# A change to a kernel

A Trainium2 kernel in raw Bass. Each change is traced through the code before it is run; then its result is given, and at the end why.

## The inputs

From the reference program:

~~~python
kernel_name = 'mk_flamingo_gated_d1_seqx_r2_5f55a1'
~~~

The reference program's inputs, by name, type and shape:

~~~text
x: float32 [8, 512, 512]
ctx_1024: float32 [8, 512, 512]
g_xattn: float32 [1]
g_ffn: float32 [1]
L0_xattn_wqg: float32 [512]
L0_xattn_bqg: float32 [512]
L0_xattn_wkg: float32 [512]
L0_xattn_bkg: float32 [512]
L0_xattn_wvg: float32 [512]
L0_xattn_bvg: float32 [512]
L0_xattn_wql: float32 [512]
L0_xattn_bql: float32 [512]
L0_xattn_wkl: float32 [512]
L0_xattn_bkl: float32 [512]
L0_xattn_wvl: float32 [512]
L0_xattn_bvl: float32 [512]
L0_xattn_wp: float32 [512]
L0_xattn_bp: float32 [512]
L0_ffn_w1: float32 [2048, 512]
L0_ffn_b1: float32 [2048]
L0_ffn_w2: float32 [512, 2048]
L0_ffn_b2: float32 [512]
~~~

## The kernel

This version passes the check below. Parts that the changes do not touch are left out, as marked.

~~~python
from contextlib import ExitStack
import concourse.bass as bass
from concourse import mybir
P = 128
F32 = mybir.dt.float32
BF16 = mybir.dt.bfloat16
ALU = mybir.AluOpType
ACT = mybir.ActivationFunctionType
AX = mybir.AxisListType
EPS = 1e-5
QP = 127.0
MIN_RANGE = 1e-6
MAGIC = 12582912.0
def gated_xattn_ffn(nc, x, ctx, ctxT, gates, cols, turned, b2, rows, blocks, w1T, w2T, out):
    B, N, D = x.shape
    HID = w1T.shape[1]
    NH = D // P
    NT = N // P
    KH = HID // P
    T = B * NT
    SCALE = float(D) ** -0.5
    PIECES = 8
    PW = NH * HID // PIECES
    SLOTS = 3
    CH = 4
    CW = KH // CH * N
    SPILLED = B - SLOTS
    MAXIMA = B * CH - 2 + 2 * KH // CH
    HEAD = P + 1
    assert (B, N, D, HID) == (8, 512, 512, 2048)
    x_v = x.rearrange("b (p i) d -> b p i d", i=NT)
    ctx_v = ctx.rearrange("b (p i) d -> b p i d", i=NT)
    out_v = out.rearrange("b (p i) d -> b p i d", i=NT)
    w1_v = w1T.rearrange("(k p) (a n) -> p k a n", p=P, a=PIECES // NH)
    w2_v = w2T.rearrange("(q k p) n -> q p k n", p=P, q=PIECES)
    spill = nc.dram_tensor("spilled_hidden", (SPILLED * CH, P, CW), F32, kind="Internal").ap()
    with ExitStack() as es:
        def sb(name, shape, dt):
            return es.enter_context(nc.sbuf_tensor(name, shape, dt))
        def sem(name):
            return es.enter_context(nc.semaphore(name))
        X = sb("X", [P, B, NT, D], F32)
        w1q = sb("w1q", [P, NH * HID], BF16)
        w2q = sb("w2q", [P, KH * D], BF16)
        ring = sb("ring", [P, SLOTS * CH, CW], F32)
        mid = sb("mid", [P, 3072], F32)
        ident = sb("ident", [P, P], F32)
        identb = sb("identb", [P, P], BF16)
        colv = sb("colv", [P, 9 * NH + KH], F32)
        tg = sb("tg", [P, 2], F32)
        st = sb("st", [P, NT, 6], F32)
        mv = sb("mv", [P, NT, 2], F32)
        ve1 = sb("ve1", [P, NT], F32)
        nmean1 = sb("nmean1", [P, NT], F32)
        rstd1 = sb("rstd1", [P, NT], F32)
        nmr1 = sb("nmr1", [P, NT], F32)
        half = sb("half", [P, T], F32)
        acol = sb("acol", [P, 65], F32)
        wp2 = sb("wp2", [P, 2 * NH], F32)
        nb = sb("nb", [P, 2 * NH], F32)
        Z = sb("Z", [P, 2 * NH], F32)
        rZ = sb("rZ", [P, 2 * NH], F32)
        rw = sb("rw", [P, 2 * NH], F32)
        ve2 = sb("ve2", [P, T], F32)
        sums = sb("sums", [P, T], F32)
        nmean = sb("nmean", [P, T], F32)
        ssq = sb("ssq", [P, T], F32)
        mxd = sb("mxd", [P, T], F32)
        rstd = sb("rstd", [P, T], F32)
        hmax = sb("hmax", [P, MAXIMA], F32)
        bias1 = sb("bias1", [P, KH], F32)
        sc = sb("sc", [P, 24], F32)
        (W1MAX, W1ALL, SW1, ISW1, W2MAX, W2ALL, SW2, ISW2, XMAX, XALL, XROOT, SX, ISX, S1,
         HMAX, HALL, SH, ISH, S2, PHALF) = (sc[:, i:i + 1] for i in range(20))
        w1max, w2max4 = hmax[:, 0:4 * NH], hmax[:, 4 * NH:4 * NH + CH]
        flat = ring[:, :, :].rearrange("p c n -> p (c n)")
        place = [0]
        def cut(n):
            place[0] += n
            assert place[0] <= 2 * CH * CW
            return flat[:, place[0] - n:place[0]]
        k_sb = [cut(NT * NH * HEAD).rearrange("p (i h e) -> p i h e", i=NT, h=NH) for _ in range(2)]
        cT_sb = [cut(NT * D).rearrange("p (h i n) -> p h i n", h=NH, i=NT) for _ in range(2)]
        q_sb = [cut(NT * D).rearrange("p (i h d) -> p i h d", i=NT, h=NH) for _ in range(2)]
        sq_sb = cut(NT * D).rearrange("p (i d) -> p i d", i=NT)
        E_sb = cut(2 * D).rearrange("p (j e) -> p j e", e=P)
        sel = cut(64)
        L_sb = cut(P)
        first_row = cut(P)
        c_sb = cut(D)
        row_vectors = sq_sb[0:1, 0:3, :].rearrange("p i d -> p (i d)")
        ones = cut(P)
        w_stage = flat[:, 2 * CH * CW:]
        w2f = w2q[:, :].bitcast(F32)
        Tn_sb = w2f[:, 0:1024].rearrange("p (j e) -> p j e", e=P)
        W2o = w2f[:, 1024:2048].rearrange("p (j e) -> p j e", e=P)
        M_sb = [w2f[:, 2048 + 512 * m:2560 + 512 * m].rearrange("p (h e) -> p h e", h=NH) for m in range(2)]
        bvb = w2f[:, 3072:4096].rearrange("p (j r) -> p j r", r=P)
        Rh = mid[:, 0:512]
        rowc = mid[:, 512:1024]
        ksum = mid[:, 1024:1536].rearrange("p (h e) -> p h e", h=NH)
        bpt = mid[:, 1536:2048]
        S_sb = mid[:, 2048:3072].rearrange("p (j e) -> p j e", e=P)
        xqT = mid[:, :].bitcast(BF16).rearrange("p (s k n) -> p s k n", s=SLOTS, k=NH)
        b2t = mid[:, 0:512]
        hq = w1q[:, :].rearrange("p (c k n) -> p c k n", c=CH, n=N)
        WQ, BQ, WV, BV = \
            [[colv[:, (4 * g + c) * NH:(4 * g + c + 1) * NH] for g in range(2)] for c in range(4)]
        WP = colv[:, 8 * NH:9 * NH]
        B1 = colv[:, 9 * NH:9 * NH + KH]
        PS = es.enter_context(nc.psum_tensor("PS", [P, 8, 512], F32))
        psG = PS[:, 0:2, 0:2 * HEAD].rearrange("p a (h e) -> p a h e", h=2)
        psT = PS[:, 2:4, :].rearrange("p a (h e) -> p (a h) e", e=P)
        psR = PS[:, 4:6, :].rearrange("p a (h e) -> p (a h) e", e=P)
        psA = PS[0:64, 4, 0:P]
        psK = PS[0:64, 5, :]
        psC = PS[:, 7, :]
        OUT_BANK = [0, 1, 6, 7]
        def spread(bank):
            return PS[:, bank, 0:P]
        H_BANK = [0, 1, 2, 3, 6, 7]
        def hidden_bank(s, h):
            return H_BANK[(KH * s + h) % len(H_BANK)]
        assert KH * SLOTS % len(H_BANK) == 0
        psX = PS[:, 4:6, :].bitcast(BF16).rearrange("p a (k n) -> p (a k) n", n=N)
        cols_in, gates_in, rows_in, blocks_in, b2_in = (sem(n) for n in
            ("cols_in", "gates_in", "rows_in", "blocks_in", "b2_in"))
        spread_done, scaled = sem("spread_done"), sem("scaled")
        x_in = [sem(f"x_in{b}") for b in range(B)]
        k_in = [sem(f"k_in{s}") for s in range(2)]
        cT_in = [sem(f"cT_in{s}") for s in range(2)]
        first_in = sem("first_in")
        w1_in = [sem(f"w1_in{k}") for k in range(NH)]
        w2_in = [sem(f"w2_in{n}") for n in range(2)]
        zeroed = sem("zeroed")
        ident_ready = sem("ident_ready")
        ones_ready = sem("ones_ready")
        consts = sem("consts")
        tanh_ready = sem("tanh_ready")
        setup = sem("setup")
        bn_done, aggr_done, ln_step, nmr_done = (sem(n) for n in ("bn_done", "aggr_done", "ln_step", "nmr_done"))
        q_done, ks_step, g_done, sk_done, rh_done = (sem(n) for n in
            ("q_done", "ks_step", "g_done", "sk_done", "rh_done"))
        a_done, aT_done, L_done, r_done = (sem(n) for n in ("a_done", "aT_done", "L_done", "r_done"))
        gw_done, s_done, exp_done = (sem(n) for n in ("gw_done", "s_done", "exp_done"))
        rz_done, rw_done, en_done, t_done, tn_done, tl_done = (sem(n) for n in
            ("rz_done", "rw_done", "en_done", "t_done", "tn_done", "tl_done"))
        m_done, c_done, row_done = (sem(n) for n in ("m_done", "c_done", "row_done"))
        o_done, x2_done, nm_done, sq_done, mxd_done = (sem(n) for n in
            ("o_done", "x2_done", "nm_done", "sq_done", "mxd_done"))
        ve_done, last_ve, rstd_done = sem("ve_done"), sem("last_ve"), sem("rstd_done")
        w1_step, w1y_done, w1q_done = (sem(n) for n in ("w1_step", "w1y_done", "w1q_done"))
        w1_all, w2_all, x_all, h_all = (sem(n) for n in ("w1_all", "w2_all", "x_all", "h_all"))
        w2_step, w2y_done, w2q_done = (sem(n) for n in ("w2_step", "w2y_done", "w2q_done"))
        xs_step, xs_pow, scales = (sem(n) for n in ("xs_step", "xs_pow", "scales"))
        y_done, xq_done, xT_done, xqT_done = (sem(n) for n in ("y_done", "xq_done", "xT_done", "xqT_done"))
        h_done, gelu_done, hm_done = (sem(n) for n in ("h_done", "gelu_done", "hm_done"))
        spilled = [sem(f"spilled{s}") for s in range(SLOTS)]
        back_in = [[sem(f"back_in{s}_{c}") for c in range(CH)] for s in range(SLOTS)]
        hs_step, hscale = sem("hs_step"), sem("hscale")
        b2_done, xb_done, hy_done, hq_done = (sem(n) for n in ("b2_done", "xb_done", "hy_done", "hq_done"))
        hq_used = [sem(f"hq_used{c}") for c in range(CH - 1)]
        product_done = sem("product_done")
        out_done, stored = sem("out_done"), sem("stored")
        def loads(b):
            return 16 * (b // 2) + 16
        def wait(eng, semaphore, n):
            if n > 0:
                eng.wait_ge(semaphore, n)
        def groups(eng, body):
            for g in range(B):
                body(g, g % SLOTS, g // SLOTS, g == B - 1)
        def positions(eng, body):
            for p in range(B):
                body(p, (p + SPILLED) % B, (p + SPILLED) % SLOTS, p // SLOTS, p % 2)
        def out_parts(p, i):
            return [(0, D // 2), (D // 2, D // 2)] if isinstance(p, int) and (p, i) == (B - 1, NT - 1) else [(0, D)]
        block = es.enter_context(nc.Block())
        @block.sync
        def _(sp):
            def load_x(b):
                sp.dma_start(X[:, b, :, :], x_v[b]).then_inc(x_in[b], 16)
            def load_k(b):
                wait(sp, ks_step, 3 * (b - 1))
                wait(sp, g_done, b - 1)
                sp.dma_start(k_sb[b % 2][:, :, :, 0:P],
                             ctx_v[b].rearrange("p i (h e) -> p i h e", h=NH)).then_inc(k_in[b % 2], 16)
            def load_cT(b):
                wait(sp, o_done, 4 * (b - 1))
                sp.dma_start(cT_sb[b % 2], ctxT[b]).then_inc(cT_in[b % 2], 16)
            def load_w1(k):
                sp.dma_start(w_stage.rearrange("p (k a n) -> p k a n", k=NH, n=PW)[:, k], w1_v[:, k]).then_inc(w1_in[k], 16)
            def load_w2(q):
                sp.wait_ge(w1q_done, q + 1)
                sp.dma_start(w_stage[:, bass.ds(q * PW, PW)].rearrange("p (k n) -> p k n", n=D),
                             w2_v[q]).then_inc(w2_in[2 * q // PIECES], 16)
            sp.dma_start(X[:, 0, 0:2, :], x_v[0][:, 0:2, :]).then_inc(first_in, 16)
            sp.dma_start(X[:, 0, 2:4, :], x_v[0][:, 2:4, :]).then_inc(x_in[0], 16)
            load_k(0)
            load_x(1)
            load_k(1)
            load_x(2)
            load_cT(0)
            load_w1(0)
            load_k(2)
            load_x(3)
            load_cT(1)
            load_w1(1)
            for b in range(2, B):
                if b + 1 < B:
                    load_k(b + 1)
# ... lines 212 to 242 left out
        def _(pool):
# ... lines 244 to 247 left out
            nc.gpsimd.memset(sel, 0.0).then_inc(zeroed, 1)
            nc.gpsimd.memset(first_row, 0.0).then_inc(zeroed, 1)
            nc.gpsimd.memset(ones, 1.0).then_inc(ones_ready, 1)
            for s in range(2):
# ... lines 252 to 258 left out
            for h in range(NH):
                pool.wait_ge(consts, 5 + h)
                nc.gpsimd.memset(first_row[32 * h:32 * h + 1, :], 1.0).then_inc(consts, 1)
            def rstd_x(b):
                pool.wait_ge(aggr_done, 4 * b + 4)
                wait(pool, q_done, 4 * b)
                nc.gpsimd.tensor_scalar(ve1[:, :], mv[:, :, 1], EPS, 1.0, ALU.add, ALU.mult).then_inc(ln_step, 1)
                nc.gpsimd.tensor_scalar(nmean1[:, :], mv[:, :, 0], -1.0, 1.0, ALU.mult, ALU.mult).then_inc(ln_step, 1)
                pool.wait_ge(ln_step, 3 * b + 2)
                nc.gpsimd.tensor_tensor(rstd1[:, :], ve1[:, :], half[:, 0:NT], ALU.pow).then_inc(ln_step, 1)
                pool.wait_ge(ln_step, 3 * b + 3)
                nc.gpsimd.tensor_tensor(nmr1[:, :], nmean1[:, :], rstd1[:, :], ALU.mult).then_inc(nmr_done, 1)
            def key_sum(b):
                pool.wait_ge(k_in[b % 2], loads(b))
                wait(pool, sk_done, b)
                k = k_sb[b % 2]
                nc.gpsimd.tensor_tensor(ksum, k[:, 0, :, 0:P], k[:, 1, :, 0:P], ALU.add).then_inc(ks_step, 1)
                for i in range(2, NT):
                    pool.wait_ge(ks_step, 3 * b + i - 1)
                    nc.gpsimd.tensor_tensor(ksum, ksum, k[:, i, :, 0:P], ALU.add).then_inc(ks_step, 1)
            def weighted(b):
                pool.wait_ge(rz_done, b + 1)
                nc.gpsimd.tensor_tensor(rw[:, :], rZ[:, :], wp2[:, :], ALU.mult).then_inc(rw_done, 1)
                pool.wait_ge(rw_done, b + 1)
                for j in range(2 * NH):
                    nc.gpsimd.tensor_scalar(E_sb[:, j, :], E_sb[:, j, :], rw[:, j:j + 1], 1.0,
                                            ALU.mult, ALU.mult).then_inc(en_done, 1)
            def rstd_out(b):
                if b < B - 1:
                    pool.wait_ge(sq_done, 4 * b + 4)
                    nc.gpsimd.tensor_scalar(ve2[:, 4 * b:4 * b + 4], ssq[:, 4 * b:4 * b + 4], 1.0 / D, EPS,
                                            ALU.mult, ALU.add).then_inc(ve_done, 1)
                if b < B - 1:
                    pool.wait_ge(ve_done, b + 1)
                else:
                    pool.wait_ge(last_ve, 1)
                nc.gpsimd.tensor_tensor(rstd[:, 4 * b:4 * b + 4], ve2[:, 4 * b:4 * b + 4], half[:, 0:4],
                                        ALU.pow).then_inc(rstd_done, 1)
            def quantise_w1(q):
                pool.wait_ge(w1_step, 4 * NH + 4)
                w = w_stage[:, q * PW:q * PW + PW]
                nc.gpsimd.tensor_scalar(w, w, ISW1, MAGIC, ALU.mult, ALU.add).then_inc(w1y_done, 1)
                pool.wait_ge(w1y_done, q + 1)
                nc.gpsimd.tensor_scalar(w1q[:, q * PW:q * PW + PW], w, -MAGIC, 1.0, ALU.add, ALU.mult).then_inc(w1q_done, 1)
# ... lines 303 to 330 left out
        def _(act):
            act.dma_start(colv[:, :], cols).then_inc(cols_in, 16)
            act.dma_start(tg[:, :], gates.to_broadcast([P, 2])).then_inc(gates_in, 16)
            act.dma_start(row_vectors, rows).then_inc(rows_in, 16)
            act.dma_start(acol[:, :], turned).then_inc(blocks_in, 16)
            act.dma_start(rowc[0:64, :], blocks).then_inc(blocks_in, 16)
            act.wait_ge(gates_in, 16)
            nc.scalar.activation(tg[:, :], tg[:, :], ACT.Tanh).then_inc(tanh_ready, 1)
            def squares(b, tiles):
                out = q_sb[0].rearrange("p i h d -> p i (h d)") if b == B - 1 else sq_sb
                if b < B - 1:
                    wait(act, mxd_done, b)
                if b < B - 2:
                    act.wait_ge(x2_done, 4 * b + 4)
                    nc.scalar.activation(nmean[:, 4 * b:4 * b + 4], sums[:, 4 * b:4 * b + 4], ACT.Copy,
                                         scale=-1.0 / D).then_inc(nm_done, 4)
                for i in tiles:
                    t = 4 * b + i
                    if b >= B - 2:
                        act.wait_ge(x2_done, t + 1)
                        nc.scalar.activation(nmean[:, t:t + 1], sums[:, t:t + 1], ACT.Copy,
                                             scale=-1.0 / D).then_inc(nm_done, 1)
                    act.wait_ge(nm_done, t + 1)
                    nc.scalar.activation(out[:, i, :], X[:, b, i, :], ACT.Square, bias=nmean[:, t:t + 1],
                                         accum_out=ssq[:, t:t + 1]).then_inc(sq_done, 1)
            def weights_out(b):
                act.wait_ge(t_done, b + 1)
                wait(act, c_done, b)
                for g in range(2):
                    nc.scalar.activation(Tn_sb[:, NH * g:NH * g + NH, :], psT[:, NH * g:NH * g + NH, :],
                                         ACT.Copy).then_inc(tn_done, 1)
            def left_rows(b):
                act.wait_ge(aT_done, b + 1)
                wait(act, r_done, b)
                nc.scalar.activation(L_sb[0:64, :], psA, ACT.Copy).then_inc(L_done, 1)
            def local_out(b):
                wait(act, o_done, 4 * (b - 1))
                for h in range(NH):
                    nc.scalar.activation(M_sb[b % 2][:, h, :], psT[:, NH + h, :], ACT.Copy,
                                         scale=WV[1][:, h:h + 1]).then_inc(tl_done, 1)
            def normalise(b):
                act.wait_ge(nmr_done, b + 1)
                wait(act, g_done, b - 1)
                for i in range(NT):
                    nc.scalar.activation(q_sb[b % 2][:, i].rearrange("p h d -> p (h d)"), X[:, b, i, :], ACT.Identity,
                                         scale=rstd1[:, i:i + 1], bias=nmr1[:, i:i + 1]).then_inc(q_done, 1)
            def exponentials(b):
                wait(act, t_done, b)
                wait(act, rz_done, b)
                for j in range(2 * NH):
                    act.wait_ge(s_done, 8 * b + j + 1)
                    nc.scalar.activation(E_sb[:, j, :], S_sb[:, j, :], ACT.Exp, scale=-1.0, bias=nb[:, j:j + 1],
                                         accum_out=Z[:, j:j + 1]).then_inc(exp_done, 1)
            normalise(0)
            act.wait_ge(cols_in, 16)
            act.wait_ge(spread_done, 1)
            for g in range(2):
                for h in range(NH):
                    nc.scalar.activation(W2o[:, NH * g + h, :], PS[:, 2 + g, h * P:(h + 1) * P], ACT.Copy,
                                         scale=WQ[g][:, h:h + 1]).then_inc(scaled, 1)
            left_rows(0)
            normalise(1)
            exponentials(0)
            for g in range(2):
                nc.scalar.activation(bvb[:, NH * g:NH * g + NH, :],
                                     BV[g].rearrange("p (h r) -> p h r", r=1).to_broadcast([P, NH, P]),
                                     ACT.Copy).then_inc(scaled, 1)
            nc.scalar.activation(bpt, psC, ACT.Copy, scale=tg[:, 0:1]).then_inc(scaled, 1)
            for b in range(B):
                weights_out(b)
                if b + 1 < B:
                    left_rows(b + 1)
                local_out(b)
                if b + 2 < B:
                    normalise(b + 2)
                if b + 1 < B:
                    exponentials(b + 1)
                if b == B - 2:
                    squares(b, range(NT - 1))
                elif b == B - 1:
                    squares(b - 1, range(NT - 1, NT))
                    squares(b, range(NT))
                else:
                    squares(b, range(NT))
            nc.scalar.preload_act_table(ACT.Gelu)
            act.wait_ge(t_done, B)
            act.wait_ge(scales, 1)
            def group(g, s, turn, last):
                act.wait_ge(spilled[s], 16 * CH * turn + 1)
                for h in range(KH):
                    c = h // (KH // CH)
                    if h == 0:
                        act.wait_ge(hm_done, turn * (CH * SLOTS) + 1)
                    if g == 1 and h == KH // 2:
                        act.wait_ge(xT_done, 3)
                    if g == 2 and h % (KH // CH) == 0:
                        act.wait_ge(w2q_done, c + 1)
                    act.wait_ge(h_done, KH * g + h + 1)
                    nc.scalar.activation(ring[:, s * CH + c, (h % CH) * N:(h % CH + 1) * N], PS[:, hidden_bank(s, h), :], ACT.Gelu,
                                         scale=S1, bias=bias1[:, h:h + 1]).then_inc(gelu_done, 1)
            groups(act, group)
            act.wait_ge(h_done, KH * B)
            act.dma_start(b2t, b2.to_broadcast([P, D])).then_inc(b2_in, 16)
            act.wait_ge(hscale, 1)
            for k in range(2 * KH // CH):
                r = ring[:, (SPILLED % SLOTS) * CH + k // (KH // CH), k % (KH // CH) * N:(k % (KH // CH) + 1) * N]
                nc.scalar.activation(r, r, ACT.Copy, scale=ISH, bias=MAGIC).then_inc(hy_done, 1)
            def chunk(s, turn, c):
                act.wait_ge(back_in[s][c], 16 * turn + 1)
                r = ring[:, s * CH + c, :]
                nc.scalar.activation(r, r, ACT.Copy, scale=ISH, bias=MAGIC).then_inc(hy_done, KH // CH)
            def position(p, g, s, turn, par):
                for c in range(2 if p == 0 else 1, CH):
                    chunk(s, turn, c)
                if not (isinstance(p, int) and p == B - 1):
                    n = (s + 1) % SLOTS
                    chunk(n, turn + (1 if n == SPILLED % SLOTS else 0), 0)
            positions(act, position)
        @block.vector
        def _(dve):
            V = nc.vector
            dve.sem_inc(out_done, 2 * NT)
            def statistics(b):
                for i in range(NT):
                    if i == 0:
                        dve.wait_ge(first_in if b == 0 else x_in[b], 16)
                        wait(dve, aggr_done, 4 * b)
                    if b == 0 and i == 2:
                        dve.wait_ge(x_in[0], 16)
                    V.bn_stats(st[:, i, :], X[:, b, i, :]).then_inc(bn_done, 1)
                wait(dve, nmr_done, b)
                for i in range(NT):
                    dve.wait_ge(bn_done, 4 * b + i + 1)
                    V.bn_aggr(mv[:, i, :], st[:, i, :]).then_inc(aggr_done, 1)
            def columns(b):
                dve.wait_ge(g_done, b + 1)
                wait(dve, aT_done, b)
                sums_q = psG[:, :, :, P].rearrange("p (g a) h -> p g a h", g=1).to_broadcast([P, 2, 2, 2])
                wq = colv[:, 0:8 * NH].rearrange("p (g c a h) -> p g c a h", g=2, c=4, a=2)[:, :, 0]
                V.tensor_tensor(acol[:, 0:64].rearrange("p (g r a h) -> p g r a h", g=2, a=2, h=2)[:, :, 0],
                                sums_q, wq, ALU.mult).then_inc(a_done, 1)
            def products(b):
                wait(dve, exp_done, 8 * b)
                if b == 0:
                    dve.wait_ge(scaled, 2 * NH)
                for g in range(2):
                    V.tensor_tensor(S_sb[:, NH * g:NH * g + NH, :].rearrange("p (a h) e -> p a h e", a=2),
                                    psG[:, :, :, 0:P],
                                    W2o[:, NH * g:NH * g + NH, :].rearrange("p (a h) e -> p a h e", a=2),
                                    ALU.mult).then_inc(gw_done, 1)
            def key_rows(b):
                dve.wait_ge(sk_done, b + 1)
                wait(dve, r_done, b)
                V.scalar_tensor_tensor(Rh[0:64, :], psK, acol[0:64, 64:65], rowc[0:64, :], ALU.add,
                                       ALU.mult).then_inc(rh_done, 1)
            def scores(b):
                dve.wait_ge(r_done, b + 1)
                dve.wait_ge(gw_done, 2 * b + 2)
                for j in range(2 * NH):
                    V.tensor_tensor_reduce(S_sb[:, j, :], S_sb[:, j, :], psR[:, j, :], -SCALE, 3.0e38, ALU.add, ALU.min,
                                           nb[:, j:j + 1]).then_inc(s_done, 1)
            def largest_square(b):
                dve.wait_ge(sq_done, 4 * b + 4)
                V.tensor_reduce(mxd[:, 4 * b:4 * b + 4], sq_sb, AX.X, ALU.max).then_inc(mxd_done, 1)
            def largest_of_tiles(b, tiles):
                out = q_sb[0].rearrange("p i h d -> p i (h d)") if b == B - 1 else sq_sb
                for i in tiles:
                    dve.wait_ge(sq_done, 4 * b + i + 1)
                    mm = V.tensor_reduce(mxd[:, 4 * b + i:4 * b + i + 1], out[:, i], AX.X, ALU.max)
                if NT - 1 in tiles:
                    mm.then_inc(mxd_done, 1)
            def w1_max(pieces):
                for n in pieces:
                    dve.wait_ge(w1_in[n // 4], 16)
                    V.tensor_reduce(w1max[:, n:n + 1], w_stage[:, n * HID // 4:(n + 1) * HID // 4], AX.X, ALU.max,
                                    apply_absolute_value=True).then_inc(w1_step, 1)
            def w1_scale():
                dve.wait_ge(w1_all, 1)
                V.tensor_reduce(W1ALL, spread(6), AX.X, ALU.max).then_inc(w1_step, 1)
                dve.wait_ge(w1_step, 4 * NH + 2)
                V.tensor_scalar(SW1, W1ALL, MIN_RANGE, 1.0 / QP, ALU.max, ALU.mult).then_inc(w1_step, 1)
                dve.wait_ge(w1_step, 4 * NH + 3)
                V.reciprocal(ISW1, SW1).then_inc(w1_step, 1)
            def w2_max(k):
                dve.wait_ge(w2_in[k // 2], 16 * PIECES // 2)
                V.tensor_reduce(w2max4[:, k:k + 1], w_stage[:, k * CW:(k + 1) * CW], AX.X, ALU.max,
                                apply_absolute_value=True).then_inc(w2_step, 1)
            def reciprocals(b):
                dve.wait_ge(exp_done, 8 * b + 8)
                wait(dve, rw_done, b)
                V.reciprocal(rZ[:, :], Z[:, :]).then_inc(rz_done, 1)
            def weighted(b):
                dve.wait_ge(rz_done, b + 1)
                V.tensor_tensor(rw[:, :], rZ[:, :], wp2[:, :], ALU.mult).then_inc(rw_done, 1)
                dve.wait_ge(rw_done, b + 1)
                for j in range(2 * NH):
                    V.tensor_scalar(E_sb[:, j, :], E_sb[:, j, :], rw[:, j:j + 1], None, ALU.mult).then_inc(en_done, 1)
            def constant_row(b):
                dve.wait_ge(scaled, 2 * NH + 3)
                dve.wait_ge(c_done, b + 1)
                wait(dve, o_done, 4 * b)
                V.tensor_tensor(c_sb, psC, bpt, ALU.add).then_inc(row_done, 1)
            def value_weights(b):
                dve.wait_ge(tn_done, 2 * b + 1)
                for h in range(NH):
                    dve.wait_ge(tl_done, NH * b + h + 1)
                    V.scalar_tensor_tensor(M_sb[b % 2][:, h, :], psT[:, h, :], WV[0][:, h:h + 1], M_sb[b % 2][:, h, :],
                                           ALU.mult, ALU.add).then_inc(m_done, 1)
            def add_product(b, tiles):
                for i in tiles:
                    dve.wait_ge(o_done, 4 * b + i + 1)
                    V.scalar_tensor_tensor(X[:, b, i, :], PS[:, OUT_BANK[i], :], 1.0, X[:, b, i, :], ALU.mult, ALU.add,
                                           accum_out=sums[:, 4 * b + i:4 * b + i + 1]).then_inc(x2_done, 1)
            def weight_constants():
                dve.wait_ge(cols_in, 16)
                dve.wait_ge(tanh_ready, 1)
                for g in range(2):
                    V.tensor_scalar(wp2[:, NH * g:NH * g + NH], WP, 2.0, tg[:, 0:1], ALU.mult, ALU.mult)
                dve.wait_ge(ident_ready, 1)
                V.tensor_copy(identb[:, :], ident[:, :]).then_inc(setup, 1)
                dve.wait_ge(setup, 1)
            statistics(0)
            weight_constants()
            statistics(1)
            dve.wait_ge(blocks_in, 32)
            for b in range(-1, B):
                if 1 <= b and b + 2 < B:
                    statistics(b + 2)
                if b == B - 2:
                    w1_max(range(9, 13))
                if b + 1 < B:
                    columns(b + 1)
                    products(b + 1)
                if 1 <= b < B - 2:
                    w1_max([b + 3])
                if b == B - 2:
                    w1_max(range(13, 16))
                    dve.wait_ge(w1_step, 4 * NH)
                    V.tensor_reduce(W1MAX, w1max, AX.X, ALU.max).then_inc(w1_step, 1)
                if 1 <= b < B - 1:
                    largest_square(b - 1)
                if b + 1 < B:
                    key_rows(b + 1)
                if b == 0:
                    w1_max(range(0, 2))
                if b == B - 2:
                    w1_scale()
                if b == B - 1:
                    largest_of_tiles(b - 1, range(NT - 1))
                    value_weights(b)
                    constant_row(b)
                    largest_of_tiles(b - 1, range(NT - 1, NT))
                elif b >= 0:
                    constant_row(b)
                    value_weights(b)
                if b + 1 < B:
                    scores(b + 1)
                if b == -1:
                    statistics(2)
                    reciprocals(0)
                    weighted(0)
                if b == 0:
# ... lines 593 to 633 left out
                def to_integers(i):
                    dve.wait_ge(y_done, 4 * g + i + 1)
                    V.tensor_scalar(xq[:, i * D:(i + 1) * D], yt[:, i, :], MAGIC, MAGIC, ALU.add,
                                    ALU.subtract).then_inc(xq_done, 1)
# ... lines 638 to 650 left out
            def evacuate(g, s):
                dve.wait_ge(xT_done, g + 1)
                for n in range(2):
                    V.tensor_copy(xqT[:, s, 2 * n:2 * n + 2], psX[:, 2 * n:2 * n + 2]).then_inc(xqT_done, 1)
            def group_max(g, s, c):
                if isinstance(g, int) and g == B - 1 and c >= CH - 2:
                    for k in range(KH // CH):
                        n = (c - (CH - 2)) * (KH // CH) + k
                        dve.wait_ge(gelu_done, KH * B - 2 * KH // CH + n + 1 + len(H_BANK))
                        V.tensor_reduce(hmax[:, B * CH - 2 + n:B * CH - 1 + n],
                                        ring[:, s * CH + c, k * N:(k + 1) * N], AX.X, ALU.max,
                                        apply_absolute_value=True).then_inc(hm_done, 1)
                    return
                dve.wait_ge(gelu_done, KH * g + (c + 1) * KH // CH + len(H_BANK))
                V.tensor_reduce(hmax[:, bass.ds(CH * g + c, 1)], ring[:, s * CH + c, :], AX.X, ALU.max,
                                apply_absolute_value=True).then_inc(hm_done, 1)
            quantise_x(0, 0, 0)
            evacuate(0, 0)
# ... lines 669 to 682 left out
            def group(g, s, turn, last):
                if g > 1 and not last:
                    quantise_x(g + 1, (s + 1) % SLOTS, turn + (s + 1) // SLOTS)
                group_max(g, s, 0)
                group_max(g, s, 1)
                if g == 0:
                    evacuate(2, 2)
                if g > 1 and not last:
                    evacuate(g + 1, (s + 1) % SLOTS)
                group_max(g, s, 2)
                group_max(g, s, 3)
# ... lines 694 to 701 left out
            V.reciprocal(ISH, SH).then_inc(hscale, 1)
            V.scalar_tensor_tensor(S2, SH, SW2, tg[:, 1:2], ALU.mult, ALU.mult).then_inc(hs_step, 1)
            def finish(p, g, par):
                dve.wait_ge(xb_done, 2 * p + 2)
                for i in range(NT):
                    dve.wait_ge(product_done, NT * p + i + 2)
                    for a, n in out_parts(p, i):
                        xi = X[:, g, i, a:a + n]
                        V.scalar_tensor_tensor(xi, PS[:, par * NT + i, a:a + n], S2, xi,
                                               ALU.mult, ALU.add).then_inc(out_done, 1)
            def chunk(p, s, c):
                dve.wait_ge(hy_done, KH * p + (c + 1) * KH // CH)
                if c < CH - 1:
                    dve.wait_ge(hq_used[c], p + 1)
                else:
                    dve.wait_ge(product_done, NT * p + 1)
                V.tensor_scalar(hq[:, c].rearrange("p k n -> p (k n)"), ring[:, s * CH + c, :], MAGIC, None,
                                ALU.subtract).then_inc(hq_done, KH // CH)
# ... lines 720 to 724 left out
            for c in range(2, CH - 1):
                chunk(0, SPILLED % SLOTS, c)
            dve.wait_ge(hs_step, 4)
            dve.wait_ge(b2_in, 16)
            V.tensor_scalar(b2t, b2t, S2, None, ALU.mult).then_inc(b2_done, 1)
            def add_bias(g, half):
                xg = X[:, g, 2 * half:2 * half + 2, :]
                V.tensor_tensor(xg, xg, b2t.rearrange("p (i d) -> p i d", i=1).to_broadcast([P, 2, D]),
                                ALU.add).then_inc(xb_done, 1)
            def position(p, g, s, turn, par):
                chunk(p, s, CH - 1)
                if not (isinstance(p, int) and p == B - 1):
                    for c in range(CH - 1):
                        if c < 2:
                            add_bias(g, c)
                        chunk(p + 1, (s + 1) % SLOTS, c)
                else:
                    add_bias(g, 0)
                    add_bias(g, 1)
                finish(p, g, par)
            dve.wait_ge(b2_done, 1)
            positions(dve, position)
        @block.tensor
        def _(pe):
            def keep_warm(n, bank=2):
                for _ in range(n):
                    nc.tensor.matmul(PS[:, bank, 0:P], ident[:, :], ident[:, :], start=True, stop=True)
            def across(bank, column):
                return nc.tensor.transpose(spread(bank), column.to_broadcast([P, P]), ident[:, :])
            def gram(b):
                pe.wait_ge(k_in[b % 2], loads(b))
                pe.wait_ge(q_done, 4 * b + 4)
                for h in range(NH):
                    if h % 2 == 0:
                        wait(pe, x2_done, 4 * (b - 2) + h // 2 + 1)
                    for i in range(NT):
                        mm = nc.tensor.matmul(psG[:, h // 2, h % 2, :], q_sb[b % 2][:, i, h, :], k_sb[b % 2][:, i, h, :],
                                              start=(i == 0), stop=(i == NT - 1))
                mm.then_inc(g_done, 1)
            def key_sums(b):
                wait(pe, s_done, 8 * b)
                pe.wait_ge(ks_step, 3 * b + 3)
                nc.tensor.matmul(psK, sel, ksum.rearrange("p h e -> p (h e)"), start=True, stop=True).then_inc(sk_done, 1)
            def turn_columns(b):
                pe.wait_ge(a_done, b + 1)
                nc.tensor.transpose(psA, acol[:, 0:64], ident[:, :]).then_inc(aT_done, 1)
            def rank_terms(b):
                pe.wait_ge(L_done, b + 1)
                pe.wait_ge(rh_done, b + 1)
                for g in range(2):
                    mm = nc.tensor.matmul(PS[:, 4 + g, :], L_sb[32 * g:32 * g + 32, :], Rh[32 * g:32 * g + 32, :],
                                          start=True, stop=True)
                mm.then_inc(r_done, 1)
            def turn_weights(b):
                wait(pe, m_done, 4 * b)
                wait(pe, tn_done, 2 * b)
                for j in range(2 * NH):
                    if j % 2 == 0:
                        pe.wait_ge(en_done, 8 * b + j + 2)
                    mm = nc.tensor.transpose(psT[:, j, :], E_sb[:, j, :], ident[:, :])
                mm.then_inc(t_done, 1)
            def constant_sums(b):
                pe.wait_ge(tn_done, 2 * b + 2)
                pe.wait_ge(scaled, 2 * NH + 3)
                wait(pe, x2_done, 4 * b)
                for h in range(NH):
                    for g in range(2):
                        mm = nc.tensor.matmul(psC[:, h * P:(h + 1) * P], bvb[:, NH * g + h, :], Tn_sb[:, NH * g + h, :],
                                              start=(g == 0), stop=(g == 1))
                mm.then_inc(c_done, 1)
            def value_product(b):
                pe.wait_ge(row_done, b + 1)
                wait(pe, x2_done, 4 * b)
                if b + 1 < B:
                    pe.wait_ge(gw_done, 2 * b + 4)
                for i in range(NT):
                    nc.tensor.matmul(PS[:, OUT_BANK[i], :], first_row[32 * i:32 * i + 32, :], c_sb[32 * i:32 * i + 32, :],
                                     start=True, stop=False)
                pe.wait_ge(cT_in[b % 2], loads(b))
                pe.wait_ge(m_done, 4 * b + 4)
                for i in range(NT):
                    for h in range(NH):
                        mm = nc.tensor.matmul(PS[:, OUT_BANK[i], h * P:(h + 1) * P], cT_sb[b % 2][:, h, i, :],
                                              M_sb[b % 2][:, h, :], start=False, stop=(h == NH - 1))
                    mm.then_inc(o_done, 1)
            pe.wait_ge(ident_ready, 1)
            keep_warm(8, 6)
            pe.wait_ge(ones_ready, 1)
            pe.wait_ge(rows_in, 16)
            for n, bank in enumerate((2, 3, 7)):
                mm = nc.tensor.matmul(PS[:, bank, :], ones[0:1, :], row_vectors[:, n * D:(n + 1) * D], start=True, stop=True)
            mm.then_inc(spread_done, 1)
            pe.wait_ge(nmr_done, 1)
            keep_warm(1, 6)
            pe.wait_ge(q_done, 1)
            keep_warm(1, 6)
            pe.wait_ge(consts, 9)
            for b in range(-1, B):
                if b + 1 < B:
                    gram(b + 1)
                if b == B - 1:
                    pe.wait_ge(scaled, 2 * NH)
                    pe.wait_ge(m_done, 4 * b)
                    pe.wait_ge(tn_done, 2 * b)
                    keep_warm(4, 2)
                if b >= 0:
                    turn_weights(b)
                if b == B - 1:
                    pe.wait_ge(s_done, 8 * B)
                    keep_warm(4, 4)
                if b + 1 < B:
                    key_sums(b + 1)
                    turn_columns(b + 1)
                if b >= 0:
                    constant_sums(b)
                if b == B - 2:
                    pe.wait_ge(w1_step, 4 * NH + 1)
                    across(6, W1MAX).then_inc(w1_all, 1)
                if b + 1 < B:
                    rank_terms(b + 1)
                if b == -1:
                    pe.wait_ge(s_done, 2)
                    keep_warm(2, 6)
                if b == B - 2:
                    pe.wait_ge(w1_step, 4 * NH + 2)
                if b >= 0:
                    value_product(b)
            def transposes(g, s):
                pe.wait_ge(xqT_done, 2 * g + 1)
                if g == 2:
                    s = 1
                xq = ring[:, s * CH + 2, 0:CW // 2].bitcast(BF16).rearrange("p (i k d) -> p i k d", i=NT, k=NH)
                for i in range(NT):
                    pe.wait_ge(xq_done, 4 * g + i + 1)
                    for k in range(NH):
                        mm = nc.tensor.transpose(psX[:, k, i * P:(i + 1) * P], xq[:, i, k, :], identb[:, :])
                mm.then_inc(xT_done, 1)
            pe.sem_inc(gelu_done, len(H_BANK))
            w1v = w1q[:, :].rearrange("p (k n) -> p k n", k=NH)
            for i in range(NT):
                pe.wait_ge(sq_done, NT * (B - 1) + i + 1)
# ... lines 866 to 879 left out
            def group(g, s, turn, last):
                for h in range(KH):
# ... lines 882 to 890 left out
                    for k in range(NH):
                        if h == 0 and k % 2 == 0:
                            pe.wait_ge(xqT_done, 2 * g + 2 + k // 2)
                        mm = nc.tensor.matmul(PS[:, hidden_bank(s, h), :], w1v[:, k, h * P:(h + 1) * P], xqT[:, s, k, :],
                                              start=(k == 0), stop=(k == NH - 1))
                    mm.then_inc(h_done, 1)
            groups(pe, group)
            w2v = w2q[:, :].rearrange("p (k n) -> p k n", k=KH)
# ... lines 899 to 909 left out
            def position(p, g, s, turn, par):
                pe.wait_ge(out_done, NT * (p + 1))
                for c in range(CH):
# ... lines 913 to 915 left out
                    for k, i in pairs:
                        kk = c * (KH // CH) + k
                        if i == 0:
                            pe.wait_ge(hq_done, KH * p + kk + 1)
                        mm = nc.tensor.matmul(PS[:, par * NT + i, :], hq[:, c, k, i * P:(i + 1) * P], w2v[:, kk, :],
                                              start=(kk == 0), stop=(kk == KH - 1))
                        if kk == KH - 1:
                            mm.then_inc(product_done, 1)
                    if c < CH - 1:
                        mm.then_inc(hq_used[c], 1)
            positions(pe, position)
_OUT = ((8, 512, 512), "float32")
def kernel(**inputs):
# ... lines 929 to 933 left out
    B, N, D = v["x"].shape
    NH = D // P
    def vec(n):
        return v["L0_xattn_" + n]
    def col(a):
        return a.reshape(-1, P).T
    def blocks():
        m = np.zeros((2, 32, D), np.float32)
        for g, c in enumerate("gl"):
            for r, n in enumerate(("bk", "wk", "bk")):
                for h in range(NH):
                    m[g, NH * r + h, h * P:(h + 1) * P] = vec(n + c)[h * P:(h + 1) * P]
        return m.reshape(64, D)
    def turned():
        m = np.zeros((P, 65), np.float32)
        for g, c in enumerate("gl"):
            for r in (1, 2):
                m[:, 32 * g + NH * r:32 * g + NH * r + NH] = col(vec("bq" + c))
            m[32 * g:32 * g + NH, 64] = 1.0
            m[32 * g + 2 * NH:32 * g + 3 * NH, 64] = N
        return m
# ... lines 955 to 968 left out
    arrays = {f"in_{n}": np.ascontiguousarray(a) for n, a in arrays.items()}
    nc = bacc.Bacc("TRN2", target_bir_lowering=False, num_devices=1)
    args = [nc.dram_tensor(n, a.shape, mb.dt.from_np(a.dtype), kind="ExternalInput").ap() for n, a in arrays.items()]
    args.append(nc.dram_tensor("out_0", _OUT[0], mb.dt.from_np(np.dtype(_OUT[1])), kind="ExternalOutput").ap())
# ... lines 973 to 976 left out
~~~

## The check

Each version is built for the chip and then run in the instruction-level simulator with its race detector on. The run must end, and the outputs must be finite and agree with the reference within bounds. A version can fail by a data race, a semaphore race, a deadlock, NaN or inf, wrong values, a read of memory that it has not written, or a refusal by the build. The simulator fills memory that was never written with NaN and refuses most reads of bytes that still belong to an earlier tile.

## Change 1, to the kernel above

~~~diff
--- before.py
+++ after.py
@@ -87,7 +87,7 @@
         sel = cut(64)
         L_sb = cut(P)
         first_row = cut(P)
-        c_sb = cut(D)
+        c_sb = cut(P)
         row_vectors = sq_sb[0:1, 0:3, :].rearrange("p i d -> p (i d)")
         ones = cut(P)
         w_stage = flat[:, 2 * CH * CW:]
@@ -99,7 +99,7 @@
         Rh = mid[:, 0:512]
         rowc = mid[:, 512:1024]
         ksum = mid[:, 1024:1536].rearrange("p (h e) -> p h e", h=NH)
-        bpt = mid[:, 1536:2048]
+        bpt = mid[:, 1536:1536 + P]
         S_sb = mid[:, 2048:3072].rearrange("p (j e) -> p j e", e=P)
         xqT = mid[:, :].bitcast(BF16).rearrange("p (s k n) -> p s k n", s=SLOTS, k=NH)
         b2t = mid[:, 0:512]
@@ -114,7 +114,7 @@
         psR = PS[:, 4:6, :].rearrange("p a (h e) -> p (a h) e", e=P)
         psA = PS[0:64, 4, 0:P]
         psK = PS[0:64, 5, :]
-        psC = PS[:, 7, :]
+        psC = PS[:, 7, 0:P]
         OUT_BANK = [0, 1, 6, 7]
         def spread(bank):
             return PS[:, bank, 0:P]
@@ -395,7 +395,9 @@
                 nc.scalar.activation(bvb[:, NH * g:NH * g + NH, :],
                                      BV[g].rearrange("p (h r) -> p h r", r=1).to_broadcast([P, NH, P]),
                                      ACT.Copy).then_inc(scaled, 1)
-            nc.scalar.activation(bpt, psC, ACT.Copy, scale=tg[:, 0:1]).then_inc(scaled, 1)
+            for h in range(NH):
+                nc.scalar.activation(bpt[32 * h:32 * h + 32, :], PS[32 * h:32 * h + 32, 7, h * P:(h + 1) * P], ACT.Copy,
+                                     scale=tg[32 * h:32 * h + 32, 0:1]).then_inc(scaled, 1)
             for b in range(B):
                 weights_out(b)
                 if b + 1 < B:
@@ -526,7 +528,7 @@
                 for j in range(2 * NH):
                     V.tensor_scalar(E_sb[:, j, :], E_sb[:, j, :], rw[:, j:j + 1], None, ALU.mult).then_inc(en_done, 1)
             def constant_row(b):
-                dve.wait_ge(scaled, 2 * NH + 3)
+                dve.wait_ge(scaled, 3 * NH + 2)
                 dve.wait_ge(c_done, b + 1)
                 wait(dve, o_done, 4 * b)
                 V.tensor_tensor(c_sb, psC, bpt, ALU.add).then_inc(row_done, 1)
@@ -785,21 +787,23 @@
                 mm.then_inc(t_done, 1)
             def constant_sums(b):
                 pe.wait_ge(tn_done, 2 * b + 2)
-                pe.wait_ge(scaled, 2 * NH + 3)
+                pe.wait_ge(scaled, 3 * NH + 2)
                 wait(pe, x2_done, 4 * b)
-                for h in range(NH):
-                    for g in range(2):
-                        mm = nc.tensor.matmul(psC[:, h * P:(h + 1) * P], bvb[:, NH * g + h, :], Tn_sb[:, NH * g + h, :],
-                                              start=(g == 0), stop=(g == 1))
+                for g in range(2):
+                    for h in range(NH):
+                        mm = nc.tensor.matmul(psC[32 * h:32 * h + 32, :], bvb[:, NH * g + h, 0:32],
+                                              Tn_sb[:, NH * g + h, :], start=(g == 0), stop=(g == 1))
                 mm.then_inc(c_done, 1)
             def value_product(b):
                 pe.wait_ge(row_done, b + 1)
                 wait(pe, x2_done, 4 * b)
                 if b + 1 < B:
                     pe.wait_ge(gw_done, 2 * b + 4)
-                for i in range(NT):
-                    nc.tensor.matmul(PS[:, OUT_BANK[i], :], first_row[32 * i:32 * i + 32, :], c_sb[32 * i:32 * i + 32, :],
-                                     start=True, stop=False)
+                for n in range(NH):
+                    for i in range(NT):
+                        h = (i + n) % NH
+                        nc.tensor.matmul(PS[:, OUT_BANK[i], h * P:(h + 1) * P], first_row[32 * h:32 * h + 32, :],
+                                         c_sb[32 * h:32 * h + 32, :], start=(n == 0), stop=False)
                 pe.wait_ge(cT_in[b % 2], loads(b))
                 pe.wait_ge(m_done, 4 * b + 4)
                 for i in range(NT):
~~~

### Trace

1. Hunks in order.
   - `c_sb = cut(P)`: the ring-backed row buffer shrinks from 512 to 128 columns, and `ones` moves down.
   - `bpt` becomes 128 columns of `mid`, from 1536.
   - `psC` becomes bank 7, columns 0:128.
   - The bpt activation becomes four, one per 32 partitions; each increments `scaled`.
   - `constant_row` waits for `scaled` 3*NH+2.
   - `constant_sums` waits the same, with four column tiles in bank 7 and loop g outside h.
   - `value_product`: 16 seed matmuls with 32-row operands replace four, in banks 0, 1, 6, 7.

2. Layout. The cuts sum as follows: k 2*2064 = 4128, cT to 8224, q to 12320, sq to 14368, E to 15392, sel to 15456, L to 15584, first_row to 15712. `c_sb` is now 15712:15840 and `ones` 15840:15968; `ones` was at 16224:16352. The limit is 16384. Both buffers stay in ring chunk 7 (14336:16384), so they gain no new neighbour in the later hidden phase. `w_stage` starts at 16384 and does not move. `ones` is written through its own name before `ones_ready`, and PE waits for that.

3. Is the `scaled` count right? The W2o loop gives 2*4 = 8, the bvb loop gives 2, and the bpt loop gives 4, for a total of 14. The new threshold is 3*4+2 = 14. All increments come from ScalarE, a strict FIFO, so 14 is reached only when everything has completed. The printed waits for 2*NH = 8 are met by the W2o copies alone, as before. Both users of bpt or bvb wait for the full 14.

4. Does the bpt loop read the right bytes? The spread matmul for n=2 writes bank 7 as `ones[0:1,:]` times the third row vector, so every partition holds all 512 values. For h=0 partitions 0:32 read columns 0:128; for h=3 partitions 96:128 read columns 384:512. Output partitions equal input partitions, and `tg[32*h:32*h+32, 0:1]` starts there too. The operands are fp32, which is legal for a ScalarE PSUM read. All 128x128 elements of bpt are written. PE next touches bank 7 in `constant_sums(0)`, behind `scaled` 14. No printed keep_warm, gram, psR or psA access in between uses bank 7.

5. `constant_sums` shapes: stationary `bvb[:, NH*g+h, 0:32]` is [128,32], moving `Tn_sb[:, NH*g+h, :]` is [128,128], output is [32,128] at partition 32h. The columns of bvb are broadcast copies, so each output row is the same sum. Starts 0, 32, 64 and 96 are legal column tiles.

6. Does a start flag clear a partial sum of another head? The order is g=0: h=0..3 with start, then g=1: h=0..3 without. All four quadrants are open at once in bank 7. The PSUM page of the Trainium skill says that `first_mm` clears the bank only on the quadrants that the matmul writes. With M=32 the start of h=1 clears partitions 32:64 only. At g=1, h=0 the bits of partitions 0:32, columns 0:128, are still set, so it adds. Different column tiles may also use one bank at once. The accumulation is sound.

7. `constant_row`: `psC` and `bpt` are both [128,128], fully written, and only one input is in PSUM. PE finishes MATMULs in program order, so `c_done` on h=3, g=1 covers the rest. For b=1, `o_done` 4 means that the seed matmuls of b=0 have finished reading c_sb. For b=7 the count is 28, reached by value_product(6). `x2_done` 4*b holds `constant_sums(b)` until add_product(b-1) has drained bank 7.

8. Seed matmul values. `first_row` is 0 except for rows 0, 32, 64, 96. With h=2 the 32-row operands select c_sb row 64, which holds head 2, and the output goes to columns 256:384. For i=0, h runs 0,1,2,3; for i=3, h runs 3,0,1,2. Each bank gets all four column blocks once. The other 31 rows of c_sb in each strip were written too, so zero meets no NaN.

9. Do the start flags of the seeds hold? At n=0, bank 7 (i=3) gets columns 384:512 with start; M=128, so the whole bank's bits clear in all quadrants, the old psC bits at columns 0:128 included. At n=1, h=0 writes columns 0:128 without start: the bits are clear, so it overwrites. The blocks are disjoint, so n=2 and n=3 do the same. The value matmuls with start=False then find every bit set and add. No second start comes in the group.

10. Could two row tiles write one bank together? That is an error for overlapping TensorE writes, and here bank 0 is written by row tiles 0, 1, 2, 3 in turn. The order is: (row 0, bank 0), (1,1), (2,6), (3,7), then (1,0), (2,1), (3,6), (0,7), then (2,0), (3,1), (0,6), (1,7), then (3,0), (0,1), (1,6), (2,7). The write (1,0) uses row tile 1, which must first finish its own (1,1), issued after (0,0) with equal length; MATMULs end in order, so (0,0) has ended. For bank 7 at n=1, (0,7) starts no earlier than (3,6), which follows the end of (3,7) on row tile 3. At n=2, (1,7) is behind (0,6), which needs tile 0 free of (0,7). At n=3, (3,0) is behind (3,1), itself after (2,0). The rotation `h = (i + n) % NH` therefore separates same-bank users. The following value matmuls take all rows, hence every tile.

11. Other engines on those banks: bank 7 is rewritten only after `row_done`, when DVE has read psC. Banks 0 and 1 are held by `gw_done` 2*b+4, so DVE has read the next gram product; bank 6 is held by `x2_done` 4*b. At b=6 the bank 6 spread is read before `w1_step` 4*NH+2, which PE waits for ahead of value_product. The waits all precede the new loop.

12. Does any new wait form a cycle? ScalarE issues all four bpt copies before `weights_out(0)`, and they carry no wait of their own; `spread_done` and `gates_in` are already waited for. `constant_row` and `constant_sums` reach 14 without needing each other. Left-out lines might mention these names; nothing printed suggests it.

13. Weighing: counts, shapes, bits and bank hand-overs all close. The riskiest access is the rotated row-tile writes into one PSUM bank, closed by `h = (i + n) % NH` with in-order MATMUL completion; next is the start flag on quarter banks, closed by `start=(n == 0)` on disjoint columns. The forecast is that the version passes.

Verdict before the run: it passes the check (chance of passing: 88 in 100).

### Result

The version failed with a data race.

~~~text
PsumBankConflict: PSUM bank conflict (core 0): PE WRITE(PS) and the earlier PE WRITE(PS) both use PSUM bank 0, partitions 0-31, and nothing orders them: the earlier instruction is PE instruction #72 and engine PE is only synchronized with PE instructions through #69. PSUM collision: two Tensor Engine matmuls from different row tiles (stationary operands at SBUF partitions 0 and 32, tiling mode 32x128) write the same PSUM bank quadrant (partitions 0-127 and 0-127) without ordering. The PE array runs different row tiles of one tiling mode concurrently; on trn2 this is NRT error 1004 (PSUM_COLLISION) at 4 or more fp32 columns per matmul and silently wrong sums at 1-2 columns.
Prior Instruction I-2367 :  PE Matmult wait:S[gw_done]>=4 out=[dt.float32@PS_set:[[4096, 128], [1, 128]]] in=[dt.float32@ring_set+15712:[[24576, 32], [1, 128]], dt.float32@ring_set+15584:[[24576, 32], [1, 128]]] start_tensor_calc=True stop_tensor_calc=False tile_size=(32, 128) tile_position=(0, 0) 
Current Instruction I-2371 :  PE Matmult out=[dt.float32@PS_set+128:[[4096, 128], [1, 128]]] in=[dt.float32@ring_set+802144:[[24576, 32], [1, 128]], dt.float32@ring_set+802016:[[24576, 32], [1, 128]]] start_tensor_calc=False stop_tensor_calc=False tile_size=(32, 128) tile_position=(32, 0) 
~~~

## Trying a fix

The message sets PE instruction #72 (I-2367), the `h=0` seed at PS columns 0:128 from partition 0, against I-2371, four matmuls later: columns 128:256, bank 0, operands from partition 32. That is `i=0` at `n=0`, then at `n=1`. They are row tiles 0 and 1, and PE is synchronized only through #69. Step 10 took in-order completion and the rotation `h = (i + n) % NH` for separation, but rotation only spaces concurrent row tiles. The change's loop in `value_product` revisits each bank from another row tile at all three round boundaries, in banks 0, 1, 6 and 7. A repair must make each round wait for the previous round's completion. A semaphore there keeps the compact `c_sb`; the other printed row-tiled pair, `rank_terms`, uses separate banks 4 and 5.

~~~diff
--- before.py
+++ after.py
@@ -146,5 +146,5 @@
         rz_done, rw_done, en_done, t_done, tn_done, tl_done = (sem(n) for n in
             ("rz_done", "rw_done", "en_done", "t_done", "tn_done", "tl_done"))
-        m_done, c_done, row_done = (sem(n) for n in ("m_done", "c_done", "row_done"))
+        m_done, c_done, row_done, seed_done = (sem(n) for n in ("m_done", "c_done", "row_done", "seed_done"))
         o_done, x2_done, nm_done, sq_done, mxd_done = (sem(n) for n in
             ("o_done", "x2_done", "nm_done", "sq_done", "mxd_done"))
@@ -801,8 +801,11 @@
                     pe.wait_ge(gw_done, 2 * b + 4)
                 for n in range(NH):
+                    wait(pe, seed_done, (NH - 1) * b + n)
                     for i in range(NT):
                         h = (i + n) % NH
-                        nc.tensor.matmul(PS[:, OUT_BANK[i], h * P:(h + 1) * P], first_row[32 * h:32 * h + 32, :],
-                                         c_sb[32 * h:32 * h + 32, :], start=(n == 0), stop=False)
+                        mm = nc.tensor.matmul(PS[:, OUT_BANK[i], h * P:(h + 1) * P], first_row[32 * h:32 * h + 32, :],
+                                              c_sb[32 * h:32 * h + 32, :], start=(n == 0), stop=False)
+                    if n < NH - 1:
+                        mm.then_inc(seed_done, 1)
                 pe.wait_ge(cT_in[b % 2], loads(b))
                 pe.wait_ge(m_done, 4 * b + 4)
~~~

The last matmul of rounds 0, 1 and 2 increments `seed_done`, and matmuls complete in order, so each wait covers all four banks of the round before. Batch b starts at 3*b and its rounds wait for 3*b+1, 3*b+2 and 3*b+3, each already issued ahead of its wait, so no cycle arises. The value matmuls use full rows, as before the change. One semaphore is added. The main risk is a later fault the first one hid, perhaps through left-out lines; it looks small. Chance of passing: 88 in 100.

The patched version passed the check.

The run confirms that a completion wait between seed rounds removes the bank conflict and that no second fault stood behind it; the patched version was not run on a chip. The patch cures the fault and keeps the compact `c_sb`. It gives up the overlap between rounds, since bank 0 also waits for banks 1, 6 and 7. The try's sentence that a repair must make each round wait for the previous round is too strong: each seed matmul has to wait only for the earlier row tile's write in its own bank, and a wait for the whole round is one way to get that. At `n=0` the wait for 3*b adds nothing: the last round of the batch before already waited for that count.

## Why change 1 failed

The Trainium skill's PSUM page lets different column tiles use one bank at once, but not different row tiles; software must synchronise those. Before the change each output bank got one seed from one row tile, so no such pair arose.

On a chip the page gives error 1004 at 4 or more fp32 columns; here there are 128. Whether the rotation's spacing would keep a given run clean was not tested.

The trace in hindsight. Step 10 asked the right question and closed it wrongly. It said that (1,0) "must first finish its own (1,1)" and that "MATMULs end in order, so (0,0) has ended". The false part is the first: a row tile need not complete one matmul before the next starts on it. MATMULs do end in order, but "so (0,0) has ended" follows only if (1,1) has ended when (1,0) starts. The arguments for the later rounds lean on the same assumption. The Trainium skill's TensorE page describes the drain of one matmul overlapping the fill of the next, and row tiles starting about 4 ns apart. The printed loop has no wait inside it, which could be seen before a run.

In-order completion does have a use: it lets one increment on the last matmul of a round stand for the whole round, once PE waits for it, as the patched version does. Step 13 closed its riskiest access with the same rotation and ordered completion, so its forecast falls with step 10. Step 9's account of bits and columns still fits the code, but it concerns values, not simultaneous access. Steps 6 and 7 keep their findings: `constant_sums` uses column tiles with full-height stationary operands.

To carry over. When matmuls from different row tiles of one tiling mode (operands starting at different 32-partition strips) write the same PSUM bank and 32-partition quadrant, look for a wait between them that implies the earlier matmul's completion, such as a semaphore wait on that matmul or on a later one; issue order, ordered completion, disjoint columns or a rotated order do not replace it.
